# A change to a kernel

A Trainium2 kernel in raw Bass. Each change is traced through the code before it is run; then its result is given, and at the end why.

## The inputs

The reference program's inputs, by name, type and shape:

~~~text
L0_attn_hidden_states: float32 [2, 512, 256]
L0_attn_Wq: float32 [256, 256]
L0_attn_Wk: float32 [256, 256]
L0_attn_Wv: float32 [256, 256]
L0_attn_Wb: float32 [256, 16]
L0_attn_bb: float32 [16]
L0_attn_Wo: float32 [256, 256]
L0_ffn_gate_w: float32 [64, 256]
L0_ffn_w_gate: float32 [64, 96, 256]
L0_ffn_w_up: float32 [64, 96, 256]
L0_ffn_w_down: float32 [64, 256, 96]
L1_attn_Wq: float32 [256, 256]
L1_attn_bq: float32 [256]
L1_attn_Wk: float32 [256, 256]
L1_attn_bk: float32 [256]
L1_attn_Wv: float32 [256, 256]
L1_attn_bv: float32 [256]
L1_attn_Wo: float32 [256, 256]
L1_attn_bo: float32 [256]
L1_ffn_gate_w: float32 [8, 256]
L1_ffn_w1: float32 [8, 512, 256]
L1_ffn_w2: float32 [8, 256, 512]
L1_ffn_w3: float32 [8, 512, 256]
~~~

## The kernel

This version passes the check below. Parts that the changes do not touch are left out, as marked.

~~~python
from contextlib import ExitStack
import numpy as np
import concourse.bass as bass
from concourse import mybir
ALU = mybir.AluOpType
ACT = mybir.ActivationFunctionType
# ... lines 7 to 12 stand in the diff
NT = N // P
KT = D // P
T = 512
H, HD = 16, 16
GH = 8
NI = T // P
UNITS = (H // GH) * (N // T)
SLOTS = 6
KR = SLOTS * HD
PART_A = (0, 0, 1, 1, 0, 2)
PART_B = (0, 1, 0, 1, 2, 0)
SB = 16
LEVELS = (16, 32, 64)
SCALE = HD ** -0.5
# ... lines 27 to 33 stand in the diff
ROWAT = {3: 0, 2: 512, 0: 896, 1: 1024}
def build_kernel(nc, a, out, stop):
    with ExitStack() as ctx:
        def sb(name, shape, dt=F32):
            return ctx.enter_context(nc.sbuf_tensor(name, shape, dt))
        def sem(name):
            return ctx.enter_context(nc.semaphore(name))
        scores = ctx.enter_context(nc.psum_tensor("scores", [P, 2, 3 * 512], F32))
        misc = ctx.enter_context(nc.psum_tensor("misc", [P, 2, 512], F32))
        X = sb("X", [P, NT, D])
        xnT = sb("xnT", [P, KT, N])
        stats = sb("stats", [P, NT, 6])
        mv = sb("mv", [P, NT, 2])
# ... lines 47 to 51 left out
        identf = cf[:, 0:128]
# ... lines 53 to 56 left out
        iota8 = cf[:, 1411:1419]
        onesf = cf[:, 1419:1420]
# ... lines 59 to 64 left out
        triu = cb[:, 512:640]
        onesb = cb[:, 640:768]
# ... lines 67 to 71 left out
        s_out, s_zf = sem("stored"), sem("slots_zeroed")
        zero = sb("zero", [P, 1024])
        base0 = cf[:, 1548:1612]
        ones2 = cf[:, 1612:1676]
        NZ = E0 * CAP * D // (P * 1024)
        xbuf = nc.dram_tensor("expert_rows", [E0 * CAP, D], F32, kind="Internal").ap()
# ... lines 78 to 83 stand in the diff
            def link(ins):
                count[0] += 1
                ins.then_inc(s, 1)
                eng.wait_ge(s, count[0])
            return link
        def dve_norm(dve, link, l, xn):
            for t in range(NT):
                ins = nc.vector.bn_stats(stats[:, t, :], X[:, t, :])
# ... lines 92 to 97 left out
            for t in range(NT):
                nc.vector.tensor_scalar(xn[:, t, :], X[:, t, :], mv[:, t, 0:1], rstd[:, t:t + 1],
                                        ALU.subtract, ALU.mult).then_inc(s_xn, 1)
        def act_std(act, l):
            act.wait_ge(s_var, l + 1)
            nc.scalar.activation(std[:], mv[:, :, 1], ACT.Sqrt, bias=eps[:, 0:1]).then_inc(s_std, 1)
# ... lines 104 to 121 left out
        with ExitStack() as att:
            def sba(name, shape, dt=F32):
                return att.enter_context(nc.sbuf_tensor(name, shape, dt))
# ... lines 125 to 163 left out
            s_sa, s_sc, s_fd, s_fa = sem("rows_ready"), sem("scores_ready"), sem("maxima_taken"), sem("exps_done")
# ... lines 165 to 167 left out
            s_den, s_ng, s_gt, s_g = sem("denominators"), sem("g_ready"), sem("g_turned"), sem("g_in_blocks")
            s_ed, s_lb, s_y, s_ys, s_z, s_z2, s_xt, s_xr = (sem("diag_stored"), sem("blocks_loaded"), sem("blocks_inverted"),
# ... lines 170 to 190 left out
            with nc.Block() as block:
                @block.tensor
                def _(pe):
# ... lines 194 to 196 left out
                    for w in range(8):
                        mt, half, c = w // 4, w // 2 % 2, w % 2
# ... lines 199 to 412 left out
                def _(dve):
# ... lines 414 to 595 left out
                def _(act):
# ... lines 597 to 602 left out
                    def rows(u, c):
# ... lines 604 to 606 left out
                        nc.scalar.copy(mrow[:, c, :], misc[0:96, c, 0:64].bitcast(BF16)).then_inc(s_mr, 1)
                    def exps(u, c, h):
                        k = use(c, u) + h
                        act.wait_ge(s_sc, k + 1)
# ... lines 611 to 614 left out
                    def key_softmax(u):
# ... lines 616 to 620 left out
                        nc.scalar.copy(bankT[:], misc[:, 0, :]).then_inc(s_dc, 1)
                    def copy_outputs(u, hh):
# ... lines 623 to 625 left out
                        else:
                            act.wait_ge(s_dt, min(u + 2, UNITS))
                        nc.scalar.copy(bankT[:], misc[:, hh, :]).then_inc(s_oc, 1)
                    rows(0, 0)
                    rows(0, 1)
                    key_softmax(0)
                    for u in range(UNITS):
                        for z in range(NZ // UNITS):
# ... lines 634 to 639 stand in the diff
                        for it in range(NI):
                            if it:
                                act.wait_ge(s_s, 3 * u + it)
                                nc.scalar.copy(bankT[:, 0:256], misc[:, 0, 0:256]).then_inc(s_sn, 1)
                            act.wait_ge(s_us, 4 * u + it + 1)
                            nc.scalar.copy(bankT[:, 256:512], misc[:, 1, 0:256]).then_inc(s_un, 1)
                        if u + 1 < UNITS:
# ... lines 647 to 656 left out
                def _(pool):
# ... lines 658 to 689 left out
                def _(sp):
# ... lines 691 to 698 left out
                    def store_parts(w):
                        mt, half, c = w // 4, w // 2 % 2, w % 2
# ... lines 701 to 718 left out
                    for u in range(UNITS):
# ... lines 720 to 729 left out
                        if u:
                            sp.wait_ge(s_y, u)
# ... lines 732 to 734 left out
                        sp.wait_ge(s_y, u + 1)
# ... lines 736 to 738 left out
                        for x, (dst, zeroed, loaded) in enumerate(((XT, s_z, s_xt), (XR, s_z2, s_xr))):
# ... lines 740 to 745 left out
                        if 1 <= u < UNITS - 1:
                            load_stacks(u + 1)
                    if stop == 1:
                        sp.wait_ge(s_xw, NT)
                        sp.dma_start(out.rearrange("(t p) d -> p t d", p=P), X[:]).then_inc(s_out, 16)
# ... lines 751 to 756 stand in the diff
            xn = sbm("xn_moe", [P, NT, D])
            gate0 = sbm("gate0", [P, KT, E0])
            pr = sbm("probs", [P, NT, E0])
            sel = sbm("sel", [P, NT, E0])
            selb = sbm("selb", [P, NT, E0], BF16)
# ... lines 762 to 767 left out
            m8 = sbm("m8", [P, NT, K0])
            V8g = sbm("V8g", [P, NT, K0])
# ... lines 770 to 773 left out
            NB = 4
            xg = sbm("xg", [P, NB, 2, D])
            wgu = sbm("wgu", [P, NB, KT, 2 * F0])
            wd = sbm("wd", [F0, NB, D])
            xgT = sbm("xgT", [P, 2, KT, CAP])
            sg = sbm("sg", [F0, 2, CAP])
            hT = sbm("hT", [F0, 2, CAP])
            yb = sbm("yb", [P, NB, 2, D])
            NG = 16
            gb = sbm("gb", [P, NG, D])
            s_gw, s_lg, s_sub, s_ex = sem("gate_loaded"), sem("logits"), sem("logits_shifted"), sem("logits_exp")
            s_sel, s_rk, s_idx, s_sc0, s_w8 = (sem("selected"), sem("ranks"), sem("slots_ready"), sem("rows_scattered"),
                                              sem("weights_ready"))
            s_ld = [sem(f"expert_loaded{j}") for j in range(NB)]
            s_t, s_xt0, s_gu, s_sl = sem("rows_turned"), sem("rows_copied"), sem("gate_up"), sem("silu_done")
            s_h, s_y0, s_yv = sem("hidden_ready"), sem("down_done"), sem("down_copied")
            s_st = [sem(f"y_stored{j}") for j in range(NB)]
            s_gb = [sem(f"gathered{j}") for j in range(NG)]
            s_acc = sem("row_added")
# ... lines 793 to 798 left out
            with nc.Block() as block:
                @block.tensor
                def _(pe):
# ... lines 802 to 823 left out
                    def down(j, e, wait):
                        pe.wait_ge(s_h, e + 1)
                        if wait:
                            pe.wait_ge(s_yv, e - 1)
                        for t in range(2):
                            ins = nc.tensor.matmul(scores[:, j % 2, 512 + t * D:512 + (t + 1) * D],
                                                   hT[:, j % 2, t * P:(t + 1) * P], wd[:, j, :], start=True, stop=True)
                        ins.then_inc(s_y0, 1)
                    def body(i, first, last):
                        for j in range(NB):
                            e = NB * i + j
                            if not (last and j == NB - 1):
                                turn((j + 1) % NB, i + (j + 1) // NB)
                            pe.wait_ge(s_xt0, e + 1)
                            for g in range(2):
                                for k in range(KT):
                                    ins = nc.tensor.matmul(scores[0:F0, j % 2, g * CAP:(g + 1) * CAP],
                                                           wgu[:, j, k, g * F0:(g + 1) * F0], xgT[:, j % 2, k, :],
                                                           start=(k == 0), stop=(k == KT - 1))
                            ins.then_inc(s_gu, 1)
                            if not (first and j == 0):
                                down((j - 1) % NB, e - 1, not (first and j < 3))
# ... lines 846 to 849 left out
                def _(dve):
# ... lines 851 to 854 left out
                    bc = [P, NT, E0]
# ... lines 856 to 870 left out
                    rk = scores[:, 1, 0:512].rearrange("p (t e) -> p t e", e=E0)
# ... lines 872 to 893 left out
                    def copy_down(j, e, n):
                        dve.wait_ge(s_y0, e + 1)
                        if n is not None:
                            dve.wait_ge(s_st[j], n * 16)
                        nc.vector.tensor_copy(yb[:, j].rearrange("p t d -> p (t d)"),
                                              scores[:, j % 2, 512:1024]).then_inc(s_yv, 1)
                    def body(i, first, last):
                        for j in range(NB):
                            e = NB * i + j
                            dve.wait_ge(s_sl, e + 1)
                            nc.vector.tensor_tensor(hT[:, j % 2, :], sg[:, j % 2, :], scores[0:F0, j % 2, CAP:2 * CAP],
                                                    ALU.mult).then_inc(s_h, 1)
                            if j:
                                copy_down(j - 1, e - 1, None if first else i)
                            elif not first:
                                copy_down(NB - 1, e - 1, None if isinstance(i, int) and i == 1 else i - 1)
                    steps(dve.Fori, E0 // NB, body)
                    copy_down(NB - 1, E0 - 1, E0 // NB - 1)
                    for g in range(NT * K0):
                        k, t = g // NT, g % NT
                        dve.wait_ge(s_gb[g % NG], 16 * (g // NG + 1))
                        if g >= NT:
                            dve.wait_ge(s_acc, g - NT + 1)
                        nc.vector.scalar_tensor_tensor(out=X[:, t, :], in0=gb[:, g % NG, :], scalar=w8[:, t, k:k + 1],
                                                       in1=X[:, t, :], op0=ALU.mult, op1=ALU.add).then_inc(s_acc, 1)
                    dve.wait_ge(s_acc, NT * K0)
                @block.scalar
                def _(act):
                    act_std(act, 1)
# ... lines 923 to 928 stand in the diff
                    def body(i, first, last):
                        for j in range(NB):
                            e = NB * i + j
                            if not (last and j == NB - 1):
                                copy_rows(j + 1, e + 1)
                            act.wait_ge(s_gu, e + 1)
                            nc.scalar.activation(sg[:, j % 2, :], scores[0:F0, j % 2, 0:CAP], ACT.Silu).then_inc(s_sl, 1)
                    copy_rows(0, 0)
                    steps(act.Fori, E0 // NB, body)
                @block.gpsimd
                def _(pool):
                    pool.wait_ge(s_idx, 2)
                    pool.wait_ge(s_zf, 16 * NZ)
                    for t in range(NT):
                        for k in range(K0):
                            pool.indirect_dma_start(
                                out=xbuf, out_offset=bass.IndirectOffsetOnAxis(ap=isc[:, t, k:k + 1], axis=0),
                                in_=xn[:, t, :], in_offset=None, bounds_check=E0 * CAP - 1,
                                oob_is_err=False).then_inc(s_sc0, 16)
                    for j in range(NB):
                        pool.wait_ge(s_st[j], 16 * (E0 // NB))
                    for g in range(NT * K0):
                        k, t = g // NT, g % NT
                        if g >= NG:
                            pool.wait_ge(s_acc, g - NG + 1)
                        pool.indirect_dma_start(
                            out=gb[:, g % NG, :], out_offset=None, in_=ybuf,
                            in_offset=bass.IndirectOffsetOnAxis(ap=ig[:, t, k:k + 1], axis=0),
                            bounds_check=E0 * CAP - 1, oob_is_err=True).then_inc(s_gb[g % NG], 16)
                @block.sync
                def _(sp):
                    sp.dma_start(gate0[:], a["gate0"].rearrange("(k p) n -> p k n", p=P)).then_inc(s_gw, 16)
                    def load_weights(j, e):
                        sp.dma_start(wgu[:, j], a["wgu0"][e].rearrange("p (k n) -> p k n", k=KT)).then_inc(s_ld[j], 16)
                        sp.dma_start(wd[:, j], a["wd0"][e]).then_inc(s_ld[j], 16)
                    def load_rows(j, e):
                        sp.dma_start(xg[:, j], xb_v[e].rearrange("(t p) d -> p t d", p=P)).then_inc(s_ld[j], 16)
                    for e in range(3):
                        load_weights(e, e)
                    sp.wait_ge(s_sc0, 16 * NT * K0)
                    for e in range(3):
                        load_rows(e, e)
                    def body(i, first, last):
                        for j in range(NB):
                            e = NB * i + j
                            if not (first and j == 0):
                                sp.wait_ge(s_y0, e)
                            if not (last and j > 0):
                                load_weights((j + 3) % NB, e + 3)
                                load_rows((j + 3) % NB, e + 3)
                            if not (first and j == 0):
                                jj = (j - 1) % NB
                                sp.wait_ge(s_yv, e)
                                sp.dma_start(yb_v[e - 1].rearrange("(t p) d -> p t d", p=P), yb[:, jj]).then_inc(s_st[jj], 16)
                    steps(sp.Fori, E0 // NB, body)
                    sp.wait_ge(s_yv, E0)
                    sp.dma_start(yb_v[E0 - 1].rearrange("(t p) d -> p t d", p=P), yb[:, NB - 1]).then_inc(s_st[NB - 1], 16)
                    if stop == 2:
                        sp.wait_ge(s_acc, NT * K0)
                        sp.dma_start(out.rearrange("(t p) d -> p t d", p=P), X[:]).then_inc(s_out, 16)
                        sp.wait_ge(s_out, 16)
        if stop == 2:
            return
        with ExitStack() as lin:
# ... lines 993 to 1019 stand in the diff
                        sp.wait_ge(s_out, 16)
                @block.tensor
                def _(pe):
                    pe_transposes(pe, 3, xn, xn_ready(pe, 2))
                    pe.wait_ge(s_xnT, 16)
                    pe.wait_ge(s_lw, 16 * 8)
                    for w in range(4):
                        mt, half = w // 2, w % 2
                        if w >= 2:
                            pe.wait_ge(s_cx, w - 1)
                        for c in range(3):
                            for k in range(KT):
                                ins = nc.tensor.matmul(scores[:, w % 2, c * T:(c + 1) * T], w1[:, c, k, mt * P:(mt + 1) * P],
                                                       xnT[:, k, half * T:(half + 1) * T],
                                                       start=(k == 0), stop=(k == KT - 1))
                        ins.then_inc(s_pr, 1)
                    pe.wait_ge(s_cx, 4)
                    for t in range(NT):
                        if t >= 2:
                            pe.wait_ge(s_xl, t - 1)
                        for k in range(KT):
                            ins = nc.tensor.matmul(misc[:, t % 2, 0:D], ctxT[:, k, t * P:(t + 1) * P], w1[:, 3, k, :],
                                                   start=(k == 0), stop=(k == KT - 1))
                        ins.then_inc(s_oo, 1)
                @block.scalar
                def _(act):
                    act_std(act, 2)
                    act_transposes(act, 3)
                    for w in range(4):
                        mt, r = w // 2, w % 2
                        act.wait_ge(s_pr, w + 1)
                        for x, c in ((0, 0), (1, 2)):
                            ins = nc.scalar.activation(relu[:, r, x, :], scores[:, r, c * T:(c + 1) * T], ACT.Relu,
                                                       bias=bias[:, c, mt:mt + 1])
                        ins.then_inc(s_re, 1)
                        act.wait_ge(s_lo, w + 1)
                        nc.scalar.activation(low[:, r], low[:, r], ACT.Exp).then_inc(s_ph, 1)
                @block.vector
                def _(dve):
                    link = chain(dve, s_kvr)
                    dve_norm(dve, link, 2, xn)
                    dve.wait_ge(s_lw, 16 * 8)
                    for w in range(4):
                        mt, half, r = w // 2, w % 2, w % 2
# ... lines 1064 to 1067 left out
                        ins.then_inc(s_lo, 1)
                        dve.wait_ge(s_ph, w + 1)
                        link(nc.vector.tensor_tensor(relu[:, r], relu[:, r], low[:, r], ALU.add))
                        link(nc.vector.scalar_tensor_tensor(out=kv[:, r, :], in0=scores[:, r, T:2 * T],
                                                            scalar=bias[:, 1, mt:mt + 1], in1=relu[:, r, 0, :],
                                                            op0=ALU.add, op1=ALU.mult))
                        link(nc.vector.tensor_tensor_scan(cum[:, r, :], onesf.to_broadcast([P, T]), kv[:, r, :],
                                                          0.0, ALU.mult, ALU.add))
                        nc.vector.scalar_tensor_tensor(out=ctxT[:, mt, half * T:(half + 1) * T], in0=cum[:, r, :],
                                                       scalar=SCALE, in1=relu[:, r, 1, :], op0=ALU.mult,
                                                       op1=ALU.mult).then_inc(s_cx, 1)
                    link(nc.vector.tensor_tensor(X[:], X[:], bo[:].unsqueeze(1).to_broadcast([P, NT, D]), ALU.add))
                    for t in range(NT):
                        dve.wait_ge(s_oo, t + 1)
                        nc.vector.tensor_tensor(X[:, t, :], misc[:, t % 2, 0:D], X[:, t, :], ALU.add).then_inc(s_xl, 1)
                    dve.wait_ge(s_xl, NT)
        if stop == 3:
            return
# ... lines 1086 to 1127 stand in the diff
                def _(pe):
                    pe_transposes(pe, 4, xn, xn_ready(pe, 3))
                    pe.wait_ge(s_xnT, 20)
                    pe.wait_ge(s_gw, 16)
                    for t in range(NT):
                        for k in range(KT):
# ... lines 1134 to 1188 stand in the diff
                    link(nc.vector.tensor_reduce(mx[:], pr[:], AX.X, ALU.add))
                    link(nc.vector.reciprocal(mx[:], mx[:]))
                    link(nc.vector.tensor_tensor(pr[:], pr[:], mx[:].unsqueeze(2).to_broadcast(bc), ALU.mult))
                    for t in range(NT):
                        ins = nc.vector.max(m8[:, t, :], pr[:, t, :])
                    link(ins)
# ... lines 1195 to 1234 stand in the diff
    r = np.arange(P)
    half = HD // 2
    inv = (np.float32(1.0) / np.power(np.float32(10000.0), np.arange(half, dtype=np.float32) / np.float32(half))).astype(np.float32)
    ang = (np.arange(T, dtype=np.float32)[:, None] * inv[None, :]).astype(np.float32)
    cos, sin = np.cos(ang).astype(np.float32), np.sin(ang).astype(np.float32)
    d = r % HD
    C = cos[:, d % half].T
    S = np.where(d[:, None] < half, -1.0, 1.0) * sin[:, d % half].T
# ... lines 1243 to 1251 left out
    first = strict.copy()
    first[0, 0] = 0
# ... lines 1254 to 1287 left out
~~~

## The check

Each version is built for the chip and then run in the instruction-level simulator with its race detector on. The run must end, and the outputs must be finite and agree with the reference within bounds. A version can fail by a data race, a semaphore race, a deadlock, NaN or inf, wrong values, a read of memory that it has not written, or a refusal by the build. The simulator fills memory that was never written with NaN and refuses most reads of bytes that still belong to an earlier tile.

## Change 1, to the kernel above

~~~diff
--- before.py
+++ after.py
@@ -7,6 +7,7 @@
 F32 = mybir.dt.float32
 BF16 = mybir.dt.bfloat16
 U32 = mybir.dt.uint32
+I32 = mybir.dt.int32
 AX = mybir.AxisListType
 P = 128
 N, D = 1024, 256
@@ -27,7 +28,9 @@
 EPS = 1e-5
 E0, F0, K0 = 64, 96, 8
 CAP = 2 * N * K0 // E0
-E1, F1 = 8, 512
+E1, F1, K1 = 8, 512, 2
+FT = F1 // P
+TL = N * K1 // P + E1 - 1
 BIG = 32768.0
 OFF = {0: 0, 1: 512, 3: 896, 2: 1024}
 WIDE = 10 * P
@@ -78,6 +81,12 @@
         ybuf = nc.dram_tensor("expert_outputs", [E0 * CAP, D], F32, kind="Internal").ap()
         xb_v = xbuf.rearrange("(e n) d -> e n d", e=E0)
         yb_v = ybuf.rearrange("(e n) d -> e n d", e=E0)
+        xs = nc.dram_tensor("sorted_rows", [TL * P, D], F32, kind="Internal").ap()
+        ys = nc.dram_tensor("sorted_outputs", [TL * P, D], F32, kind="Internal").ap()
+        xs_v = xs.rearrange("(t p) d -> t p d", p=P)
+        ys_v = ys.rearrange("(t p) d -> t p d", p=P)
+        s_zf1, s_w1 = sem("sorted_rows_zeroed"), sem("ffn1_weights")
+        NZ1 = -(-TL // 4)
         xb_z = xbuf.rearrange("(z p n) d -> z p (n d)", z=NZ, p=P)
         def chain(eng, s):
             count = [0]
@@ -634,6 +643,10 @@
                             if u == 0 and z == 0:
                                 act.wait_ge(s_ones, 2)
                             act.dma_start(xb_z[u * (NZ // UNITS) + z], zero[:]).then_inc(s_zf, 16)
+                        for z in range(NZ1 if u + 1 == UNITS else 0):
+                            n = min(4, TL - 4 * z)
+                            act.dma_start(xs[4 * z * P:(4 * z + n) * P, :].rearrange("(p n) d -> p (n d)", n=n),
+                                          zero[:, 0:n * D]).then_inc(s_zf1, 16)
                         if u + 1 < UNITS:
                             rows(u + 1, 0)
                             rows(u + 1, 1)
@@ -751,6 +764,12 @@
                         sp.wait_ge(s_out, 16)
         if stop == 1:
             return
+        w13 = sb("w13", [P, E1, KT, 2 * F1])
+        w2 = sb("w2", [P, E1, FT, D])
+        w1 = sb("w_lin", [P, 4, KT, D])
+        bias = sb("bias_lin", [P, 3, KT])
+        bo = sb("bo", [P, D])
+        s_lw = sem("lin_weights")
         with ExitStack() as moe:
             def sbm(name, shape, dt=F32):
                 return moe.enter_context(nc.sbuf_tensor(name, shape, dt))
@@ -923,6 +942,15 @@
                     act_transposes(act, 2)
                     act.wait_ge(s_sub, 1)
                     nc.scalar.activation(pr[:], pr[:], ACT.Exp).then_inc(s_ex, 1)
+                    for i, name in enumerate(("wk1", "wv1", "wq1", "wo1")):
+                        act.dma_start(w1[:, i], a[name].rearrange("(k p) n -> p k n", p=P)).then_inc(s_lw, 16)
+                    for i, name in enumerate(("bk1", "bv1", "bq1")):
+                        act.dma_start(bias[:, i, :], a[name].rearrange("(k p) -> p k", p=P),
+                                     allow_slow_non_contiguous=True).then_inc(s_lw, 16)
+                    act.dma_start(bo[:], a["bo1"].partition_broadcast(P)).then_inc(s_lw, 16)
+                    for e in range(E1):
+                        act.dma_start(w13[:, e], a["w13"][e].rearrange("p (k n) -> p k n", k=KT)).then_inc(s_w1, 16)
+                        act.dma_start(w2[:, e], a["w2"][e].rearrange("p (k n) -> p k n", k=FT)).then_inc(s_w1, 16)
                     def copy_rows(j, e):
                         act.wait_ge(s_t, e + 1)
                         nc.scalar.copy(xgT[:, j % 2].rearrange("p k n -> p (k n)"), misc[:, j % 2, :]).then_inc(s_xt0, 1)
@@ -993,27 +1021,18 @@
             def sbl(name, shape, dt=F32):
                 return lin.enter_context(nc.sbuf_tensor(name, shape, dt))
             xn = sbl("xn_lin", [P, NT, D])
-            w1 = sbl("w_lin", [P, 4, KT, D])
-            bias = sbl("bias_lin", [P, 3, KT])
-            bo = sbl("bo", [P, D])
             low = sbl("low", [P, 2, 2, T])
             relu = sbl("relu", [P, 2, 2, T])
             kv = sbl("kv", [P, 2, T])
             cum = sbl("cum", [P, 2, T])
             ctxT = sbl("ctxT", [P, KT, N])
             s_re = sem("lin_relu")
-            s_lw, s_pr, s_lo, s_ph, s_cx, s_oo, s_xl, s_kvr = (
-                sem("lin_weights"), sem("lin_projected"), sem("lin_low"), sem("lin_phi"), sem("lin_context"),
+            s_pr, s_lo, s_ph, s_cx, s_oo, s_xl, s_kvr = (
+                sem("lin_projected"), sem("lin_low"), sem("lin_phi"), sem("lin_context"),
                 sem("lin_out"), sem("lin_added"), sem("lin_chain"))
             with nc.Block() as block:
                 @block.sync
                 def _(sp):
-                    for i, name in enumerate(("wk1", "wv1", "wq1", "wo1")):
-                        sp.dma_start(w1[:, i], a[name].rearrange("(k p) n -> p k n", p=P)).then_inc(s_lw, 16)
-                    for i, name in enumerate(("bk1", "bv1", "bq1")):
-                        sp.dma_start(bias[:, i, :], a[name].rearrange("(k p) -> p k", p=P),
-                                     allow_slow_non_contiguous=True).then_inc(s_lw, 16)
-                    sp.dma_start(bo[:], a["bo1"].partition_broadcast(P)).then_inc(s_lw, 16)
                     if stop == 3:
                         sp.wait_ge(s_xl, NT)
                         sp.dma_start(out.rearrange("(t p) d -> p t d", p=P), X[:]).then_inc(s_out, 16)
@@ -1086,42 +1105,83 @@
         with ExitStack() as ffn:
             def sbf(name, shape, dt=F32):
                 return ffn.enter_context(nc.sbuf_tensor(name, shape, dt))
-            FT = F1 // P
             xn = sbf("xn_ffn", [P, NT, D])
             gate1 = sbf("gate1", [P, KT, E1])
-            pr = sbf("probs1", [P, NT, E1])
+            bc = [P, NT, E1]
+            pr = sbf("probs1", bc)
             mx = sbf("mx1", [P, NT])
-            m8 = sbf("m81", [P, NT, E1])
-            i8 = sbf("i81", [P, NT, E1], U32)
-            f8 = sbf("f81", [P, NT, E1])
-            wt = sbf("wt1", [P, NT, 2])
+            m8 = sbf("m81", bc)
+            i8 = sbf("i81", bc, U32)
+            f8 = sbf("f81", bc)
             den2 = sbf("den2", [P, NT])
-            one = sbf("one1", [P, 2, NT, E1])
-            comb = sbf("comb1", [P, NT, E1])
-            w13 = sbf("w13", [P, 2, KT, 2 * F1])
-            w2 = sbf("w2", [P, 2, FT, D])
-            sg = sbf("sg1", [P, 2, T])
-            hT = sbf("hT1", [P, 2, FT, N])
+            wt = sbf("wt1", [P, NT, K1])
+            one = sbf("one1", [P, K1, NT, E1])
+            selb = sbf("selb1", bc, BF16)
+            cnt = sbf("counts1", [P, E1])
+            over = sbf("over1", [P, E1, E1])
+            tiles = sbf("tiles1", [P, E1])
+            ends = sbf("ends1", [P, E1])
+            first_slot = sbf("first_slot1", [P, E1])
+            past = sbf("past1", [1, TL, E1])
+            owner_f = sbf("owner_f", [1, TL])
+            owner = sbf("owner", [1, TL], I32)
+            pos = sbf("pos1", bc)
+            at_k = sbf("at_k1", [P, K1, NT, E1])
+            slot_f = sbf("slot_f1", [P, K1, NT])
+            slots = sbf("slots1", [P, K1, NT], U32)
+            xg = sbf("xg1", [P, 2, D])
+            xgT = sbf("xgT1", [P, 2, KT, P])
+            sg = sbf("sg1", [P, 2, F1])
+            hid = sbf("hid1", [P, 2, F1])
+            hT = sbf("hT1", [P, 2, F1])
+            yb = sbf("yb1", [P, 2, D])
+            gb = sbf("gb1", [P, K1 * NT, D])
             s_gw, s_lg, s_sub, s_ex = sem("gate1_loaded"), sem("logits1"), sem("shifted1"), sem("exp1")
-            s_lnk = sem("chain1")
-            s_ld = [sem("ffn_loaded0"), sem("ffn_loaded1")]
-            s_gu, s_sl, s_h, s_y, s_acc, s_cmb = (sem("gate_up1"), sem("silu1"), sem("hidden1"), sem("down1"),
-                                                  sem("added1"), sem("combine1"))
-            IT = 2 * FT
+            s_lnk, s_sel, s_rk = sem("chain1"), sem("selected1"), sem("ranks1")
+            s_own, s_sl1, s_sc = sem("owners_ready"), sem("slots1_ready"), sem("rows_scattered1")
+            s_ld = [sem("rows_loaded0"), sem("rows_loaded1")]
+            s_xt, s_xc, s_g, s_u = sem("rows_turned1"), sem("rows_copied1"), sem("gate1_done"), sem("up1_done")
+            s_sl, s_h, s_th, s_hc = sem("silu1"), sem("hidden1"), sem("hidden_turned1"), sem("hidden_copied1")
+            s_y, s_yc = sem("down1"), sem("down1_copied")
+            s_st = [sem("y1_stored0"), sem("y1_stored1")]
+            assert K1 * NT == NG
+            s_acc = sem("added1")
+            def pairs_of_tiles(fori, body):
+                body(0, 0)
+                body(1, 1)
+                body(2, 0)
+                body(3, 1)
+                with fori(2, TL // 2) as i:
+                    body(2 * i, 0)
+                    body(2 * i + 1, 1)
+                body(TL - 1, (TL - 1) % 2)
             with nc.Block() as block:
                 @block.sync
                 def _(sp):
                     sp.dma_start(gate1[:], a["gate1"].rearrange("(k p) n -> p k n", p=P)).then_inc(s_gw, 16)
-                    def load(j, e):
-                        sp.dma_start(w13[:, j], a["w13"][e].rearrange("p (k n) -> p k n", k=KT)).then_inc(s_ld[j], 16)
-                        sp.dma_start(w2[:, j], a["w2"][e].rearrange("p (k n) -> p k n", k=FT)).then_inc(s_ld[j], 16)
+                    def load(t, j):
+                        sp.dma_start(xg[:, j, :], xs_v[t]).then_inc(s_ld[j], 16)
+                    def store(t, j):
+                        sp.wait_ge(s_yc, t + 1)
+                        sp.dma_start(ys_v[t], yb[:, j, :]).then_inc(s_st[j], 16)
+                    sp.wait_ge(s_sc, 16 * K1 * NT)
                     load(0, 0)
                     load(1, 1)
-                    with sp.Fori(0, E1 // 2 - 1) as i:
-                        for j in range(2):
-                            sp.wait_ge(s_y, (2 * i + j + 1) * NT)
-                            load(j, 2 * i + j + 2)
-                    sp.wait_ge(s_acc, NT * E1)
+                    def body(t, j):
+                        if not (isinstance(t, int) and t + 2 >= TL):
+                            sp.wait_ge(s_xt, t + 1)
+                            load(t + 2, j)
+                        if not (isinstance(t, int) and t == 0):
+                            store(t - 1, 1 - j)
+                    for t in range(4):
+                        body(t, t % 2)
+                    with sp.Fori(2, TL // 2 - 1) as i:
+                        body(2 * i, 0)
+                        body(2 * i + 1, 1)
+                    for t in range(TL - 3, TL):
+                        body(t, t % 2)
+                    store(TL - 1, (TL - 1) % 2)
+                    sp.wait_ge(s_acc, NT * K1)
                     sp.dma_start(out.rearrange("(t p) d -> p t d", p=P), X[:]).then_inc(s_out, 16)
                     sp.wait_ge(s_out, 16)
                 @block.tensor
@@ -1134,55 +1194,95 @@
                             ins = nc.tensor.matmul(misc[:, 0, t * E1:(t + 1) * E1], xnT[:, k, t * P:(t + 1) * P],
                                                    gate1[:, k, :], start=(k == 0), stop=(k == KT - 1))
                     ins.then_inc(s_lg, 1)
-                    pe.wait_ge(s_cmb, 1)
-                    def gate_up(j, i, first):
-                        pe.wait_ge(s_ld[j], (i + 1) * 32)
-                        for q in range(IT):
-                            ft, half = q // 2, q % 2
-                            if not (first and q < 2):
-                                pe.wait_ge(s_h, (2 * i + j) * IT + q - 1)
-                            for g in range(2):
-                                for k in range(KT):
-                                    c = g * F1 + ft * P
-                                    ins = nc.tensor.matmul(scores[:, q % 2, g * T:(g + 1) * T], w13[:, j, k, c:c + P],
-                                                           xnT[:, k, half * T:(half + 1) * T],
-                                                           start=(k == 0), stop=(k == KT - 1))
-                            ins.then_inc(s_gu, 1)
-                    def down(j, e, first):
-                        pe.wait_ge(s_h, (e + 1) * IT)
-                        for t in range(NT):
-                            if not (first and t < 2):
-                                pe.wait_ge(s_acc, e * NT + t - 1)
-                            for f in range(FT):
-                                ins = nc.tensor.matmul(misc[:, t % 2, 0:D], hT[:, j, f, t * P:(t + 1) * P],
-                                                       w2[:, j, f, :], start=(f == 0), stop=(f == FT - 1))
-                            ins.then_inc(s_y, 1)
-                    gate_up(0, 0, True)
-                    gate_up(1, 0, False)
-                    down(0, 0, True)
-                    with pe.Fori(1, E1 // 2) as i:
-                        gate_up(0, i, False)
-                        down(1, 2 * i - 1, False)
-                        gate_up(1, i, False)
-                        down(0, 2 * i, False)
-                    down(1, E1 - 1, False)
+                    pe.wait_ge(s_sel, 1)
+                    for q in range(NT):
+                        nc.tensor.matmul(scores[:, 0, T:T + E1], onesb, selb[:, q, :], start=(q == 0), stop=(q == NT - 1))
+                    for t in range(NT):
+                        for q in range(t + 1):
+                            ins = nc.tensor.matmul(scores[:, 0, t * E1:(t + 1) * E1], triu if q == t else onesb,
+                                                   selb[:, q, :], start=(q == 0), stop=(q == t))
+                    ins.then_inc(s_rk, 1)
+                    pe.wait_ge(s_own, 1)
+                    pe.wait_ge(s_sl1, 1)
+                    pe.wait_ge(s_w1, 16 * 2 * E1)
+                    def turn_x(t, j):
+                        if isinstance(t, int):
+                            pe.wait_ge(s_ld[j], 16 * (t // 2 + 1))
+                        else:
+                            pe.wait_ge(s_ld[j], 8 * (t - j) + 16)
+                        if not (isinstance(t, int) and t == 0):
+                            pe.wait_ge(s_xc, t)
+                        for k in range(KT):
+                            ins = nc.tensor.transpose(misc[:, 1, k * P:(k + 1) * P], xg[:, j, k * P:(k + 1) * P], identf)
+                        ins.then_inc(s_xt, 1)
+                    def project(t, j, e, g, s):
+                        for k in range(KT):
+                            ins = nc.tensor.matmul(scores[:, j, g * F1:(g + 1) * F1], xgT[:, j, k, :],
+                                                   w13[:, bass.ds(e, 1), k, g * F1:(g + 1) * F1].rearrange("p e n -> p (e n)"),
+                                                   start=(k == 0), stop=(k == KT - 1))
+                        ins.then_inc(s, 1)
+                    def turn_h(t, j):
+                        pe.wait_ge(s_h, t + 1)
+                        if not (isinstance(t, int) and t < 2):
+                            pe.wait_ge(s_hc, t - 1)
+                        for f in range(FT):
+                            ins = nc.tensor.transpose(scores[:, j, 2 * F1 + f * P:2 * F1 + (f + 1) * P],
+                                                      hid[:, j, f * P:(f + 1) * P], identf)
+                        ins.then_inc(s_th, 1)
+                    def down(t, j, e):
+                        pe.wait_ge(s_hc, t + 1)
+                        if not (isinstance(t, int) and t == 0):
+                            pe.wait_ge(s_yc, t)
+                        for f in range(FT):
+                            ins = nc.tensor.matmul(misc[:, 0, 0:D], hT[:, j, f * P:(f + 1) * P],
+                                                   w2[:, bass.ds(e, 1), f, :].rearrange("p e n -> p (e n)"),
+                                                   start=(f == 0), stop=(f == FT - 1))
+                        ins.then_inc(s_y, 1)
+                    def expert(t):
+                        return pe.value_load(owner[0:1, bass.ds(t, 1)], min_val=0, max_val=E1 - 1)
+                    def body(t, j):
+                        if not (isinstance(t, int) and t + 1 == TL):
+                            turn_x(t + 1, 1 - j)
+                        pe.wait_ge(s_xc, t + 1)
+                        if not (isinstance(t, int) and t < 2):
+                            pe.wait_ge(s_sl, t - 1)
+                        e = expert(t)
+                        project(t, j, e, 0, s_g)
+                        if not (isinstance(t, int) and t == 0):
+                            turn_h(t - 1, 1 - j)
+                        project(t, j, e, 1, s_u)
+                        if not (isinstance(t, int) and t == 0):
+                            down(t - 1, 1 - j, expert(t - 1))
+                    turn_x(0, 0)
+                    pairs_of_tiles(pe.Fori, body)
+                    turn_h(TL - 1, (TL - 1) % 2)
+                    down(TL - 1, (TL - 1) % 2, expert(TL - 1))
                 @block.scalar
                 def _(act):
                     act_std(act, 3)
                     act_transposes(act, 4)
                     act.wait_ge(s_sub, 1)
                     nc.scalar.activation(pr[:], pr[:], ACT.Exp).then_inc(s_ex, 1)
-                    with act.Fori(0, E1) as e:
-                        for q in range(IT):
-                            act.wait_ge(s_gu, e * IT + q + 1)
-                            nc.scalar.activation(sg[:, q % 2, :], scores[:, q % 2, 0:T], ACT.Silu).then_inc(s_sl, 1)
+                    def copy_x(t, j):
+                        act.wait_ge(s_xt, t + 1)
+                        if not (isinstance(t, int) and t < 2):
+                            act.wait_ge(s_u, t - 1)
+                        nc.scalar.copy(xgT[:, j].rearrange("p k n -> p (k n)"), misc[:, 1, 0:KT * P]).then_inc(s_xc, 1)
+                    def body(t, j):
+                        if not (isinstance(t, int) and t + 1 == TL):
+                            copy_x(t + 1, 1 - j)
+                        act.wait_ge(s_g, t + 1)
+                        if not (isinstance(t, int) and t < 2):
+                            act.wait_ge(s_h, t - 1)
+                        nc.scalar.activation(sg[:, j, :], scores[:, j, 0:F1], ACT.Silu).then_inc(s_sl, 1)
+                    copy_x(0, 0)
+                    pairs_of_tiles(act.Fori, body)
                 @block.vector
                 def _(dve):
                     link = chain(dve, s_lnk)
                     dve_norm(dve, link, 3, xn)
                     dve.wait_ge(s_lg, 1)
                     lg = misc[:, 0, 0:NT * E1].rearrange("p (t e) -> p t e", e=E1)
-                    bc = [P, NT, E1]
                     link(nc.vector.tensor_reduce(mx[:], lg, AX.X, ALU.max))
                     nc.vector.tensor_tensor(pr[:], lg, mx[:].unsqueeze(2).to_broadcast(bc), ALU.subtract).then_inc(s_sub, 1)
                     dve.wait_ge(s_ex, 1)
@@ -1195,40 +1295,82 @@
                     for t in range(NT):
                         ins = nc.vector.max_index(i8[:, t, :], m8[:, t, :], pr[:, t, :])
                     link(ins)
-                    nc.vector.tensor_copy(f8[:], i8[:])
+                    link(nc.vector.tensor_copy(f8[:], i8[:]))
+                    for k in range(K1):
+                        ins = nc.vector.tensor_tensor(one[:, k], iota8.unsqueeze(1).to_broadcast(bc),
+                                                      f8[:, :, k].unsqueeze(2).to_broadcast(bc), ALU.is_equal)
+                    link(ins)
+                    nc.vector.tensor_tensor(selb[:], one[:, 0], one[:, 1], ALU.add).then_inc(s_sel, 1)
                     link(nc.vector.tensor_tensor(den2[:], m8[:, :, 0], m8[:, :, 1], ALU.add))
                     link(nc.vector.reciprocal(den2[:], den2[:]))
-                    link(nc.vector.tensor_tensor(wt[:], m8[:, :, 0:2], den2[:].unsqueeze(2).to_broadcast([P, NT, 2]), ALU.mult))
-                    for t in range(NT):
-                        for k in range(2):
-                            ins = nc.vector.tensor_scalar(one[:, k, t, :], iota8, f8[:, t, k:k + 1], wt[:, t, k:k + 1],
-                                                          ALU.is_equal, ALU.mult)
+                    link(nc.vector.tensor_tensor(wt[:], m8[:, :, 0:K1], den2[:].unsqueeze(2).to_broadcast([P, NT, K1]), ALU.mult))
+                    dve.wait_ge(s_rk, 1)
+                    steps_of = base0[:, 0:E1]
+                    sq = [P, E1, E1]
+                    link(nc.vector.tensor_scalar(cnt[:], scores[:, 0, T:T + E1], float(CAP // P), None, ALU.mult))
+                    link(nc.vector.tensor_tensor(over[:], cnt[:].unsqueeze(2).to_broadcast(sq),
+                                                 steps_of.unsqueeze(1).to_broadcast(sq), ALU.is_gt))
+                    link(nc.vector.tensor_reduce(tiles[:], over[:], AX.X, ALU.add))
+                    link(nc.vector.tensor_tensor_scan(ends[:], onesf.to_broadcast([P, E1]), tiles[:], 0.0, ALU.mult, ALU.add))
+                    link(nc.vector.tensor_tensor(first_slot[:], ends[:], tiles[:], ALU.subtract))
+                    link(nc.vector.tensor_scalar(first_slot[:], first_slot[:], float(P), -1.0, ALU.mult, ALU.add))
+                    rk = scores[:, 0, 0:NT * E1].rearrange("p (t e) -> p t e", e=E1)
+                    link(nc.vector.tensor_tensor(pos[:], rk, first_slot[:].unsqueeze(1).to_broadcast(bc), ALU.add))
+                    for k in range(K1):
+                        ins = nc.vector.tensor_tensor(at_k[:, k], pos[:], one[:, k], ALU.mult)
                     link(ins)
-                    nc.vector.tensor_tensor(comb[:], one[:, 0], one[:, 1], ALU.add).then_inc(s_cmb, 1)
-                    dve.wait_ge(s_cmb, 1)
-                    def hidden(j, e):
-                        for q in range(IT):
-                            ft, half = q // 2, q % 2
-                            dve.wait_ge(s_sl, e * IT + q + 1)
-                            nc.vector.tensor_tensor(hT[:, j, ft, half * T:(half + 1) * T], sg[:, q % 2, :],
-                                                    scores[:, q % 2, T:2 * T], ALU.mult).then_inc(s_h, 1)
-                    def add(e, first):
+                    link(nc.vector.tensor_reduce(slot_f[:], at_k[:], AX.X, ALU.add))
+                    nc.vector.tensor_copy(slots[:], slot_f[:]).then_inc(s_sl1, 1)
+                    link(nc.vector.tensor_scalar(cnt[:], ends[:], float(CAP), None, ALU.mult))
+                    tq = [1, TL, E1]
+                    link(nc.vector.tensor_tensor(past[:], base0[0:1, 0:TL].unsqueeze(2).to_broadcast(tq),
+                                                 cnt[0:1, :].unsqueeze(1).to_broadcast(tq), ALU.is_ge))
+                    link(nc.vector.tensor_reduce(owner_f[:], past[:], AX.X, ALU.add))
+                    nc.vector.tensor_scalar(owner[:], owner_f[:], float(E1 - 1), None, ALU.min).then_inc(s_own, 1)
+                    def copy_h(t, j):
+                        dve.wait_ge(s_th, t + 1)
+                        nc.vector.tensor_copy(hT[:, j, :], scores[:, j, 2 * F1:3 * F1]).then_inc(s_hc, 1)
+                    def copy_y(t, j):
+                        dve.wait_ge(s_y, t + 1)
+                        if not (isinstance(t, int) and t < 2):
+                            dve.wait_ge(s_st[j], 16 * (t // 2) if isinstance(t, int) else 8 * (t - j))
+                        nc.vector.tensor_copy(yb[:, j, :], misc[:, 0, 0:D]).then_inc(s_yc, 1)
+                    def body(t, j):
+                        if not (isinstance(t, int) and t == 0):
+                            copy_h(t - 1, 1 - j)
+                        dve.wait_ge(s_sl, t + 1)
+                        dve.wait_ge(s_u, t + 1)
+                        nc.vector.tensor_tensor(hid[:, j, :], sg[:, j, :], scores[:, j, F1:2 * F1], ALU.mult).then_inc(s_h, 1)
+                        if not (isinstance(t, int) and t == 0):
+                            copy_y(t - 1, 1 - j)
+                    pairs_of_tiles(dve.Fori, body)
+                    copy_h(TL - 1, (TL - 1) % 2)
+                    copy_y(TL - 1, (TL - 1) % 2)
+                    for k in range(K1):
                         for t in range(NT):
-                            dve.wait_ge(s_y, e * NT + t + 1)
-                            if not first:
-                                dve.wait_ge(s_acc, (e - 1) * NT + t + 1)
-                            nc.vector.scalar_tensor_tensor(out=X[:, t, :], in0=misc[:, t % 2, 0:D],
-                                                           scalar=comb[:, t, bass.ds(e, 1)], in1=X[:, t, :],
-                                                           op0=ALU.mult, op1=ALU.add).then_inc(s_acc, 1)
-                    hidden(0, 0)
-                    hidden(1, 1)
-                    add(0, True)
-                    with dve.Fori(1, E1 // 2) as i:
-                        hidden(0, 2 * i)
-                        add(2 * i - 1, False)
-                        hidden(1, 2 * i + 1)
-                        add(2 * i, False)
-                    add(E1 - 1, False)
+                            dve.wait_ge(s_gb[k * NT + t], 16 * (NT * K0 // NG + 1))
+                            if k:
+                                dve.wait_ge(s_acc, t + 1)
+                            nc.vector.scalar_tensor_tensor(out=X[:, t, :], in0=gb[:, k * NT + t, :], scalar=wt[:, t, k:k + 1],
+                                                           in1=X[:, t, :], op0=ALU.mult, op1=ALU.add).then_inc(s_acc, 1)
+                @block.gpsimd
+                def _(pool):
+                    pool.wait_ge(s_sl1, 1)
+                    pool.wait_ge(s_zf1, 16 * NZ1)
+                    for k in range(K1):
+                        for t in range(NT):
+                            pool.indirect_dma_start(
+                                out=xs, out_offset=bass.IndirectOffsetOnAxis(ap=slots[:, k, t:t + 1], axis=0),
+                                in_=xn[:, t, :], in_offset=None, bounds_check=TL * P - 1,
+                                oob_is_err=True).then_inc(s_sc, 16)
+                    pool.wait_ge(s_st[0], 16 * ((TL + 1) // 2))
+                    pool.wait_ge(s_st[1], 16 * (TL // 2))
+                    for k in range(K1):
+                        for t in range(NT):
+                            pool.indirect_dma_start(
+                                out=gb[:, k * NT + t, :], out_offset=None, in_=ys,
+                                in_offset=bass.IndirectOffsetOnAxis(ap=slots[:, k, t:t + 1], axis=0),
+                                bounds_check=TL * P - 1, oob_is_err=True).then_inc(s_gb[k * NT + t], 16)
 _INS = ['L0_attn_hidden_states']
 STOP = 0
 def shape_constants():
~~~

### Trace

1. The diff, in order.
   - Constants: I32, K1 = 2, FT = 4, TL = 1024*2/128 + 7 = 23.
   - DRAM `xs`, `ys` (23 tiles of 128 rows), sems `s_zf1`, `s_w1`, NZ1 = 6.
   - Attention, scalar queue: zero stores into `xs`.
   - `w13`, `w2`, `w1`, `bias`, `bo`, `s_lw` become long-lived. Their loads move to the scalar queue in the MoE block, and the sync loads in the linear block go.
   - FFN: new buffers and sems. PE ranks by counting matmuls, then runs 23 tiles with expert weights picked by register. ACT, DVE and SP get matching loops, and GpSimd gets a scatter and a gather.

2. Zeroing. z = 0..4 has n = 4 and covers rows 0..2559. z = 5 has n = min(4, 3) = 3 and covers rows 2560..2943. `zero[:, 0:n * D]` is at most 1024 columns, its full width. The first trip at u = 0 waited `s_ones` 2. GpSimd waits `16 * NZ1` = 96, the full sum of six. Every row of `xs` is therefore written before it is loaded.

3. SBUF space in the MoE scope, per partition. Long-lived: X 8192, xnT 8192, stats and mv 256, cf at least 6704, cb at least 1536, zero 4096, w13 65536, w2 32768, w1 8192, bias 24, bo 1024. Sum 136520.
   MoE printed: xn 8192, gate0 512, pr and sel 4096, selb 1024, m8 and V8g 512, xg 8192, wgu 6144, wd 4096, xgT 4096, sg and hT 4096, yb 8192, gb 16384. Sum 65536.
   Total 202056 bytes against about 208 KiB = 212992 usable (Trainium skill, SBUF page). About 10.9 KB is left for the unprinted declarations. Arrays of [P, NT, E0] fp32 take 2048 each, so several fit, but the total cannot be formed. This stays a risk, not a finding.

4. FFN space: 136520 plus xn 8192, gb 16384, sg, hid and hT 12288, xg, xgT and yb 6144, and small arrays. That is well below the limit.

5. Do the moved loads have waits? `s_lw` gets 8 increments of 16 = 128. PE and DVE wait `16 * 8`, and ACT's read of `bias` follows `s_pr`, which follows PE's wait. `s_w1` gets 16 of 16 = 256, and PE waits `16 * 2 * E1` = 256 before any projection. Only full sums are waited for, as the skill's DMA page requires. The writes start after the attention block ended, and no MoE tensor shares their bytes.

6. Routing. `selb` is one[0] + one[1], after a link. Counts go to scores[:, 0, 512:520] (bank 1), ranks to bank 0 at columns 8t..8t+7. Could `start` in group t + 1 harm group t? The skill's PSUM page says the flag clears bits, not data; group t is already finished, so its values stand.
   DVE: cnt = 2 * count, compared with `base0` taken as 0, 256, 512... For count 129, 258 > 0 and 258 > 256 give 2 tiles; for 128 it gives 1; for 0 it gives 0. `base0` is filled in lines left out, as is whether `triu` includes the diagonal, which the -1 in `first_slot` needs. The tile sum is at most 16 + 7 = 23, so slots stay below 2944. The owner is the number of `ends` at or below t, capped at 7; tiles past the end read zeros with expert 7, harmlessly.
   `cnt` is overwritten only after linked readers. The unlinked copy into `slots` reads `slot_f`, which nobody writes again.

7. Is `owner` read before it is ready? PE waits `s_own` 1 ahead of the first `value_load`. PE also waits `s_sl1`, after DVE's reads of both scores banks. The rhs slice is [P, 512] and the output 512 fp32, one bank.

8. Loop trips. `pairs_of_tiles`: 0, 1, 2, 3, then i = 2..10 for 4..21, then 22. SP: 0..3, i = 2..9 for 4..19, then 20, 21, 22; t = 20 loads 22, and the last store is 22. The wait for tile 22 is 8*22 + 16 = 192 = 12 loads of the even slot. For odd tile 5, 8*(5-1) + 16 = 48 = three loads.
   Two loads on one sem cannot overlap: load t + 2 waits `s_xt` t + 1, after PE waited for load t in full.

9. Buffer reuse at middle tile t = 6, j = 0.
   - Gate bank: PE waits `s_sl` 5, silu of tile 4.
   - Up bank: `turn_h(5)` waited `s_h` 6, so tile 4's product is read.
   - Bank at 2*F1: `turn_h(6)` waits `s_hc` 5, the copy of tile 4.
   - misc 1: `turn_x(6)` waits `s_xc` 6; misc 0: `down(6)` waits `s_yc` 6.
   - xgT: `copy_x(6)` waits `s_u` 5. sg: silu waits `s_h` 5.
   - hid: `copy_h(5)` waited `s_th` 6, so tile 4 has been turned.
   - hT: `copy_h(6)` follows `copy_y(5)`, which waited `s_y` 6, past down of tile 4.
   - yb: `copy_y(6)` waits `s_st[0]` 48, stores 0, 2 and 4. The symbolic form 8*(6-0) agrees.
   Simultaneous readers and writers are in different banks of the eight.

10. Can the loops block? PE at t needs load t + 1, issued by SP at t - 1 before `store(t-2)`. SP passes `store(t-2)` on `copy_y(t-2)`, which needs down(t-2) of PE trip t - 1. ACT copies x of t + 1 before silu t, and PE turns x of t + 1 first in trip t. `down(t-1)` needs `copy_h(t-1)`, DVE's first act in trip t, while `turn_h(t-1)` precedes it on PE. No cycle.

11. GpSimd. The scatter reads `xn`, complete through `s_xn`, logits and DVE's chain to `s_sl1`. SP waits 16*16 = 256 on `s_sc`. The gather waits 192 and 176, matching 12 even and 11 odd stores. Old `s_gb` totals are 4*16 = 64 each, all waited for, and the new wait is 16*(64//16 + 1) = 80. For k = 1, `s_acc` t + 1 covers X[:, t]. The output store waits 16.

12. The linear block's sync body only loses loads; no wait was there to lose. Semaphore names printed are distinct.

13. Weighing: no printed line gives a race, a hang or a wrong count. The main exposure is the unprinted part of the MoE scope's space, then the contents of `base0`. The riskiest new access is the register-indexed read of `w13`, closed by `pe.wait_ge(s_w1, 16 * 2 * E1)` and `pe.wait_ge(s_own, 1)`. The forecast is a pass, with a build refusal over space as the main alternative.

Verdict before the run: it passes the check (chance of passing: 73 in 100).

### Result

The version passed the check.

## Why change 1 passed

A near version failed with a semaphore race:

~~~text
SemaphoreRace: DVE (I-9036) waits for semaphore $244 gathered1_0 >= 16, which can be met by Pool (I-9131) (incremented it to 16) and also by Pool (I-9155) (incremented it to 32): on hardware the wait may pass after either.
~~~

From that version to this one:

~~~diff
--- before.py
+++ after.py
@@ -1145,5 +1145,5 @@
             s_y, s_yc = sem("down1"), sem("down1_copied")
             s_st = [sem("y1_stored0"), sem("y1_stored1")]
-            s_gb = [sem(f"gathered1_{t}") for t in range(NT)]
+            assert K1 * NT == NG
             s_acc = sem("added1")
             def pairs_of_tiles(fori, body):
@@ -1349,5 +1349,5 @@
                     for k in range(K1):
                         for t in range(NT):
-                            dve.wait_ge(s_gb[t], 16 * (k + 1))
+                            dve.wait_ge(s_gb[k * NT + t], 16 * (NT * K0 // NG + 1))
                             if k:
                                 dve.wait_ge(s_acc, t + 1)
@@ -1371,5 +1371,5 @@
                                 out=gb[:, k * NT + t, :], out_offset=None, in_=ys,
                                 in_offset=bass.IndirectOffsetOnAxis(ap=slots[:, k, t:t + 1], axis=0),
-                                bounds_check=TL * P - 1, oob_is_err=True).then_inc(s_gb[t], 16)
+                                bounds_check=TL * P - 1, oob_is_err=True).then_inc(s_gb[k * NT + t], 16)
 _INS = ['L0_attn_hidden_states']
 STOP = 0
~~~

The easiest place to break was the wait for the gathered rows. The near version signalled gathers k = 0 and k = 1 of one row tile on one semaphore, `s_gb[t]`, and waited `16 * (k + 1)`. The Pool block issues all sixteen gathers with no wait between them, so both gathers of a tile can be in flight. The message says this: DVE's wait for `gathered1_0 >= 16` "can be met by Pool (I-9131)" and "also by Pool (I-9155)".

The passing version signals with `.then_inc(s_gb[k * NT + t], 16)`. The index runs 0 to 15, and `assert K1 * NT == NG` ties that to the sixteen semaphores of the MoE part. The MoE part puts 64 gathers on them, four each, so each stands at 64. DVE has waited for every one of those increments before the later block. The new wait, `16 * (NT * K0 // NG + 1)` = 80, can be met only by the one gather that raises that semaphore in this block.

The rule comes from the message and from the Trainium skill's DMA page: one semaphore per in-flight slot, because another transfer's early engine completions can fill the count. That partial landing was not run here.

On a chip. No chip run of this version is shown, and a pass in the simulator leaves that open.

The trace in hindsight. The forecast was right. Step 11 decided it: old totals 64, all waited for, new wait 80. That recounts: 64 gathers over 16 semaphores is four each, 4*16 = 64, plus 16. It did not say that each gather of the block has its own semaphore, which is the point on which the near version failed, and step 13 named the `w13` read as the riskiest access instead. Steps 3 and 6 rested on left-out lines: the MoE scope's unprinted tensors, the contents of `base0` and the diagonal of `triu`. The pass settles the space doubt, and it settles those constants as far as the check's inputs exercise them.

To carry over. Where a block issues several DMAs with no wait between them, check that no two in flight raise one semaphore on which a consumer waits for a total that counts one and not the other. If semaphores of an earlier block are reused, count their old total into each new threshold, and check that each increment a wait does not count is ordered after that wait or after the increments that it counts.
